# A change to a kernel

A Trainium2 kernel in Tile. Each change is traced through the code before it is run; then its result is given, and at the end why.

## The inputs

From the reference program:

~~~python
kernel_name = 'mk_conv_preact_d2_conv_nchw32_f4a4f8'
def setup_inputs(seed: int = 0):
    np.random.seed(seed)
    _w = jnp.asarray
    def _rec_inputs():
        import jax
        import jax.numpy as jnp
        _gk = jax.random.key(seed)
        x = 0.007807 + 0.1251 * jax.random.normal(jax.random.fold_in(_gk, 1), (32, 32, 128, 128), jnp.float32)
        return x
    x = _rec_inputs()
    def _L0_conv_setup():
        import jax, jax.numpy as jnp
        import numpy as np
        NUM_ITER = 5
        B_S, C, N_C = (32, 32, 128)
        key = jax.random.key(seed)
        X = jax.random.normal(key, (B_S, C, N_C, N_C), dtype=jnp.float32)
        A = jnp.einsum('bcij,bckj->bcik', X, X) / N_C
        A = A + 0.001 * jnp.eye(N_C, dtype=jnp.float32)
        return {'A': A}
    _L0_conv_all = _L0_conv_setup()
    _L0_conv_in = {k: v for k, v in _L0_conv_all.items() if k in ()}
    del _L0_conv_all
    def _L1_conv_setup():
        import jax, jax.numpy as jnp
        import numpy as np
        M1 = 32
        M2 = 32
        key = jax.random.key(seed)
        k1, k2, k3 = jax.random.split(key, 3)
        in_ch, out_ch = (32, 32)
        scale = 1.0 / (in_ch * out_ch)
        x = jax.random.normal(k1, (8, in_ch, 256, 256), dtype=jnp.float32)
        weights1 = scale * jax.random.uniform(k2, (in_ch, out_ch, M1, M2), dtype=jnp.float32)
        weights2 = scale * jax.random.uniform(k3, (in_ch, out_ch, M1, M2), dtype=jnp.float32)
        return {'x': x, 'weights1': weights1, 'weights2': weights2}
    _L1_conv_all = _L1_conv_setup()
    _L1_conv_in = {k: v for k, v in _L1_conv_all.items() if k in ('weights1', 'weights2', )}
    del _L1_conv_all
    return {
        "x": x,
        "L1_conv_weights1": _L1_conv_in["weights1"],
        "L1_conv_weights2": _L1_conv_in["weights2"],
    }
~~~

## The kernel

This version passes the check below.

~~~python
from contextlib import ExitStack
import concourse.bass as bass
import concourse.tile as tile
from concourse import mybir
from concourse.masks import make_identity
from concourse._compat import with_exitstack
F32 = mybir.dt.float32
AF = mybir.ActivationFunctionType
ALU = mybir.AluOpType
AX = mybir.AxisListType
PSUM = bass.MemoryType.PSUM
DRAM = bass.MemoryType.DRAM
P = 128
B = 32
C = 32
G = 16
LANES, LESS = 7, 4
FAR, NEAR = 20 / 7, 13 / 4
GROUPS = (21, 8, 3)
QA = 3 + 12 ** (1 / 3)
QR = 2 * QA - 9
QD = 39 / QA
EYE = 36 / 16
QS = EYE / QD
MS = -QA * QS
FIRST = GROUPS[0] - 1
NB = 8
EPS = 1e-5
K = 64
KK = 16
L = 32
T_FW = slice(0, 64)
T_FH = slice(64, 192)
T_IH = slice(192, 320)
T_IW = slice(320, 576)
T_COLS = 576
@with_exitstack
def conv_preact_kernel(
    ctx: ExitStack,
    tc: tile.TileContext,
    x: bass.AP,
    xt_in: bass.AP,
    wk: bass.AP,
    table: bass.AP,
    out: bass.AP,
):
    nc = tc.nc
    const = ctx.enter_context(tc.tile_pool(name="const", bufs=1))
    dram = ctx.enter_context(tc.tile_pool(name="dram", bufs=1, space=DRAM))
    tab = const.tile([P, T_COLS], F32, name="tab")
    nc.sync.dma_start(out=tab, in_=table)
    ident = const.tile([P, P], F32, name="ident")
    make_identity(nc, ident)
    eye1 = const.tile([P, 1, P], F32, name="eye")
    nc.vector.tensor_scalar_mul(eye1[:, 0, :], ident, EYE)
    eye = eye1.to_broadcast([P, 4, P])
    avg_mean = const.tile([P, P], F32, name="avg_mean")
    nc.vector.memset(avg_mean, -1.0 / 512)
    avg_v = const.tile([P, 1], F32, name="avg_v")
    nc.vector.memset(avg_v, 0.5 / (P * P))
    avg_0 = const.tile([P, 1], F32, name="avg_0")
    nc.vector.memset(avg_0, -P * P / 256)
    mid = [dram.tile([P, C, P], F32, name=f"mid{b}", tag=f"mid{b}") for b in range(B)]
    xs, od = [], []
    for i, n in enumerate(GROUPS):
        few = n <= NB
        shape = [KK // 2, P, n, 64] if few else [KK, P, B, 32]
        xs.append(dram.tile(shape, F32, name=f"xs{i}", tag=f"xs{i}"))
        shape = [KK, 4, 32, 8 * C] if few else [KK, 4, B, L * C]
        od.append(dram.tile(shape, F32, name=f"od{i}", tag=f"od{i}"))
    where = [(i, b) for i, n in enumerate(GROUPS) for b in range(n)]
    stp = ctx.enter_context(tc.tile_pool(name="stp", bufs=3))
    up = ctx.enter_context(tc.tile_pool(name="up", bufs=1))
    sp = ctx.enter_context(tc.tile_pool(name="sp", bufs=1))
    small = ctx.enter_context(tc.tile_pool(name="small", bufs=1))
    phase = ctx.enter_context(ExitStack())
    sets = phase.enter_context(tc.tile_pool(name="sets", bufs=1))
    ps8 = ctx.enter_context(tc.tile_pool(name="ps8", bufs=8, space=PSUM))
    first = ExitStack()
    early = first.enter_context(tc.tile_pool(name="early", bufs=1, side="right"))
    modes = inv = None
    diags, plain = [], []
    def change():
        nonlocal modes, inv, early
        first.close()
        early = None
        modes = ctx.enter_context(tc.tile_pool(name="modes", bufs=1, side="right"))
        inv = ctx.enter_context(tc.tile_pool(name="inv", bufs=1, side="right"))
        for i in range(2):
            diags.append(modes.tile([P, 2048], F32, name=f"diag{i}"))
            plain.append(modes.tile([P, 1024], F32, name=f"plain{i}"))
    tail = False
    def page(name):
        return modes.tile([P, 1024], F32, tag="page", name=name, bufs=3)
    def bank():
        return ps8.tile([P, 4, P], F32, tag="ps", name="ps")
    def root(v, n, tag, f=1.0):
        s0 = small.tile([P, n], F32, tag=f"{tag}_s0", name=f"{tag}_s0")
        nc.scalar.activation(s0, v, AF.Sqrt, scale=1.0 / (f * f))
        q = small.tile([P, n], F32, tag=f"{tag}_q", name=f"{tag}_q")
        nc.vector.reciprocal(q, s0)
        nc.vector.tensor_mul(q, q, v)
        nc.vector.scalar_tensor_tensor(q, q, 1.0 / (f * f), s0, ALU.mult, ALU.add)
        s = small.tile([P, n], F32, tag=f"{tag}_s", name=f"{tag}_s", bufs=2)
        nc.vector.tensor_scalar_mul(s, q, 0.5 * f)
        return s
    def moments(st, tag):
        per = st.shape[1] // G
        f = st.rearrange("p (g c) (e t) -> p g (c e) t", c=per, t=3)
        ms = small.tile([P, G], F32, tag=f"{tag}_ms", name=f"{tag}_ms")
        nc.vector.tensor_reduce(ms, f[:, :, :, 1], AX.X, ALU.add)
        yield
        pm = bank()[:, 0, 0:G]
        nc.tensor.matmul(pm, avg_mean, ms, start=True, stop=True)
        nm = small.tile([P, G], F32, tag=f"{tag}_nm", name=f"{tag}_nm", bufs=2)
        nc.vector.tensor_scalar_mul(nm, pm, 2 / per)
        d = small.tile([P, G, 2 * per], F32, tag=f"{tag}_d", name=f"{tag}_d")
        nc.vector.tensor_tensor(
            d, f[:, :, :, 1], nm[:, :, None].to_broadcast([P, G, 2 * per]), ALU.add
        )
        nc.vector.tensor_mul(d, d, d)
        nc.vector.scalar_tensor_tensor(d, d, 128.0 / per, f[:, :, :, 2], ALU.mult, ALU.add)
        return ms, nm, d
    kept = tc.keep_in_program_order
    def prep(b, made):
        st = small.tile([P, C, 6], F32, tag="a_st", name=f"a_st{b}", bufs=2)
        tiles = []
        def load(i):
            t = stp.tile([P, 4, P], F32, tag="xs", name=f"xs{b}_{i}")
            kept(nc.scalar.dma_start(out=t, in_=xt_in[b, :, 4 * i : 4 * i + 4, :]))
            tiles.append(t)
        for i in range(3):
            load(i)
        yield
        for i in range(C // 4):
            for c in range(4):
                nc.vector.bn_stats(st[:, 4 * i + c, :], tiles[i][:, c, :])
            yield
            if i + 3 < C // 4:
                load(i + 3)
        _, nm, d = yield from moments(st, "a")
        q = small.tile([P, C], F32, tag="a_qs", name=f"a_qs{b}")
        nc.vector.tensor_reduce(
            q, d.rearrange("p g (c e) -> p (g c) e", e=2), AX.X, ALU.add
        )
        yield
        pq = bank()[:, 0, 0:C]
        nc.tensor.matmul(pq, avg_mean, q, start=True, stop=True)
        v = small.tile([P, C + G], F32, tag="a_v", name=f"a_v{b}")
        nc.vector.tensor_scalar_mul(v[:, 0:C], pq, -512 / (P * P))
        yield
        vg = small.tile([P, G], F32, tag="a_vg", name=f"a_vg{b}")
        nc.vector.tensor_reduce(
            vg, v[:, 0:C].rearrange("p (g c) -> p g c", c=2), AX.X, ALU.add
        )
        nc.vector.tensor_scalar(v[:, C:], vg, 0.5, EPS, ALU.mult, ALU.add)
        s = root(v, C + G, "a_r")
        iv = small.tile([P, C + G], F32, tag="a_inv", name=f"a_inv{b}")
        nc.vector.reciprocal(iv, s)
        yield
        sc = small.tile([P, C], F32, tag="a_sc", name=f"a_sc{b}", bufs=2)
        nc.vector.tensor_scalar_mul(sc, iv[:, 0:C], MS / P)
        n = small.tile([P, G, 2], F32, tag="a_n", name=f"a_n{b}")
        nc.vector.tensor_tensor(
            n,
            s[:, 0:C].rearrange("p (g c) -> p g c", c=2),
            iv[:, C:, None].to_broadcast([P, G, 2]),
            ALU.mult,
        )
        nn = small.tile([P, C], F32, tag="a_nn", name=f"a_nn{b}")
        nc.vector.tensor_scalar_mul(
            nn, n.rearrange("p g c -> p (g c)"), P * (1.5 / EYE) ** 2
        )
        sn = root(nn, C, "a_t")
        scr = small.tile([P, C], F32, tag="a_scr", name=f"a_scr{b}", bufs=2)
        nc.vector.tensor_scalar_mul(scr, sc, QR * QS / MS)
        off = small.tile([P, G, 2], F32, tag="a_off", name=f"a_off{b}", bufs=2)
        nc.vector.tensor_tensor(
            off,
            scr.rearrange("p (g c) -> p g c", c=2),
            nm[:, :, None].to_broadcast([P, G, 2]),
            ALU.mult,
        )
        off = off.rearrange("p g c -> p (g c)")
        offm = small.tile([P, C], F32, tag="a_offm", name=f"a_offm{b}", bufs=2)
        nc.vector.tensor_scalar_mul(offm, off, MS / (QR * QS))
        made[b] = (nm, sc, offm, sn, scr, off)
        yield
    rooms = dict(b=(6, 2), xt=(10, 5), x=(4, 3), r=(4, 3), v=(3, 3), w=(3, 3), q=(3, 3), y=(4, 3))
    rooms.update(m=(3, 3), mb=(2, 1), t=(3, 2), y4=(2, 2), turn=(0, 3))
    turns = dict.fromkeys(rooms, 0)
    def four(tag, far):
        n, more = rooms[tag]
        if far:
            turns[tag] += 1
            if turns[tag] % (n + more) >= n:
                return early.tile([P, 4, P], F32, tag=tag + "_early", name=tag, bufs=more)
        return sets.tile([P, 4, P], F32, tag=tag, name=tag, bufs=n)
    def taken(ps, tag, far, f=1.0):
        t = four(tag, far)
        if f == 1.0:
            nc.scalar.copy(t, ps)
        else:
            nc.scalar.mul(t, ps, f)
        return t
    def plus(ps, f, t, tag, far):
        s = four(tag, far)
        nc.vector.scalar_tensor_tensor(s, ps, f, t, ALU.mult, ALU.add)
        return s
    def blocks(t):
        return t.rearrange("p c x -> p (c x)").rearrange("p (a c j) -> p a c j", a=4, c=4)
    def plus_eye(mb, far):
        r = four("r", far)
        if far:
            nc.gpsimd.tensor_tensor(
                blocks(r).rearrange("p a c j -> p c a j"),
                mb.rearrange("p c (a j) -> p c a j", a=4),
                eye.rearrange("p c (a j) -> p c a j", a=4),
                ALU.add,
            )
        else:
            nc.gpsimd.tensor_tensor(r, mb, eye, ALU.add)
        return r
    def products(lhsT, rhs):
        ps = bank()
        for j in range(4):
            nc.tensor.matmul(ps[:, j, :], lhsT[:, j], rhs[:, j], start=True, stop=True)
        return ps
    def transposed(t):
        ps = bank()
        for j in range(4):
            nc.tensor.transpose(ps[:, j, :], t[:, j, :], ident)
        return ps
    def is_far(b):
        return 0 < b < FIRST
    raw = {}
    def fetch(b, g):
        xt, t = four("xt", is_far(b)), four("b", is_far(b))
        kept(nc.scalar.dma_start(out=t, in_=x[b, :, 4 * g : 4 * g + 4, :]))
        kept(nc.scalar.dma_start(out=xt, in_=xt_in[b, :, 4 * g : 4 * g + 4, :]))
        raw[b, g] = xt, t
    norms = []
    def staged(b, g, nm, sc, offm, sn, scr, off):
        m = four("x", is_far(b))
        xt, mb = raw.pop((b, g))
        def on_scalar(t, x, offset, scale, c):
            c = slice(c, c + 1)
            kept(
                nc.scalar.activation(t, x, AF.Identity, bias=offset[:, c], scale=scale[:, c])
            )
        for j in range(4):
            c = 4 * g + j
            if j < 2 or not is_far(b):
                kept(
                    nc.gpsimd.tensor_scalar(
                        m[:, j, :],
                        xt[:, j, :],
                        nm[:, c // 2 : c // 2 + 1],
                        sc[:, c : c + 1],
                        ALU.add,
                        ALU.mult,
                    )
                )
            else:
                on_scalar(m[:, j, :], xt[:, j, :], offm, sc, c)
            on_scalar(mb[:, j, :], mb[:, j, :], off, scr, c)
            yield
        ready.append((xt, m, mb, plus_eye(mb, is_far(b))))
        yield
    def quartic(m, mb, r, far):
        v = plus(products(mb, m), -1 / (QA * QR * QS), m, "v", far)
        if far:
            t = four("turn", far)
            nc.vector.transpose(blocks(t), v.rearrange("p c (b i) -> p b c i", b=4))
            held = dram.tile([P, 512], F32, name="turn", tag="turn", bufs=8)
            kept(nc.sync.dma_start(out=held, in_=t.rearrange("p c x -> p (c x)")))
            yield
            w = four("w", far)
            wb = blocks(w).rearrange("p a c j -> p a (c j)")
            for b in range(4):
                rows = slice(32 * b, 32 * b + 32)
                src = held[:, P * b : P * b + P].rearrange("(a i) x -> i a x", a=4)
                kept(nc.sync.dma_start(out=wb[rows], in_=src))
            yield
            yield
            nc.gpsimd.tensor_tensor(w, w, r, ALU.add)
            w = blocks(w).rearrange("p a c j -> p c a j")
        else:
            yield
            w = plus(transposed(v), 1.0, r, "w", far)
        yield
        q = plus(products(v, w), 1 / (16 * QS * QS), eye, "q", far)
        yield
        if far:
            yield
        return q
    def newton(g, sn, xt, m, mb, r, far):
        q = yield from quartic(m, mb, r, far)
        y = taken(products(q, m), "y", far, 1 / MS)
        yield
        m = taken(products(q, y), "m", far, MS)
        yield
        mb = taken(transposed(m), "mb", far, QR * QS / MS)
        r = plus_eye(mb, far)
        yield
        q = yield from quartic(m, mb, r, far)
        pw, py = products(q, m), products(q, y)
        w, y = taken(pw, "t", far, 1 / MS), four("y4", far)
        for j in range(4):
            c = 4 * g + j
            nc.scalar.mul(y[:, j, :], py[:, j, :], sn[:, c : c + 1])
        yield
        t = plus(products(w, q), -0.5 * EYE / 1.5, eye, "t", far)
        yield
        if far:
            yield
        nc.vector.tensor_tensor(xt, products(t, y), xt, ALU.add)
        yield
    folds = {}
    settled = []
    def settle(b, g, st, xt):
        kept(nc.sync.dma_start(out=mid[b][:, 4 * g : 4 * g + 4, :], in_=xt))
        if g % 2 == 0:
            folds[b, g // 2] = sets.tile([P, 8, P], F32, tag="fold", name=f"fold{b}_{g}", bufs=3)
        f = folds[b, g // 2][:, 4 * (g % 2) : 4 * (g % 2) + 4, :]
        for half, op in enumerate((ALU.add, ALU.subtract)):
            nc.gpsimd.tensor_tensor(
                f[:, :, 64 * half : 64 * half + 64], xt[:, :, 0:64], xt[:, :, 64:128], op
            )
        for j in range(2):
            nc.vector.bn_stats(
                st[:, 2 * g + j, :], xt[:, 2 * j : 2 * j + 2, :].rearrange("p c h -> p (c h)")
            )
        settled.append((b, g))
        yield
    def forward(b, q, u):
        fs = [folds.pop((b, 2 * q + i)) for i in range(2)]
        ps = bank()
        out = ps.rearrange("p j x -> p (j x)").rearrange("p (c h) -> p c h", h=64)
        cos, sin = (slice(T_FW.start + 32 * i, T_FW.start + 32 * i + 32) for i in range(2))
        for i in (1, 0):
            rows = slice(64 * i + 32, 64 * i + 64)
            kept(
                nc.tensor.matmul(
                    out[rows, :, 1:64], tab[:, sin], fs[i][:, :, 65:128], start=True, stop=True
                )
            )
            rows = slice(64 * i, 64 * i + 32)
            kept(
                nc.tensor.matmul(out[rows], tab[:, cos], fs[i][:, :, 0:64], start=True, stop=True)
            )
        for i in (1, 0):
            rows = slice(64 * i + 32, 64 * i + 64)
            kept(
                nc.tensor.matmul(
                    out[rows, :, 0], tab[:, cos], fs[i][:, :, 64], start=True, stop=True
                )
            )
        sw = sp.tile([P, 4, P], F32, tag="sp", name="sw", bufs=2)
        nc.scalar.copy(sw, ps)
        yield
        ps = transposed(sw)
        for i in range(2):
            c = 8 * q + 4 * i
            nc.scalar.copy(
                u[:, :, :, c : c + 4].rearrange("h s l c -> h (s l) c"),
                ps[:, :, 64 * i : 64 * i + 64].rearrange("h c m -> h m c"),
            )
        yield
    def spectrum(b, u, st):
        uv = u.rearrange("h s (t e l) c -> h s e t (l c)", e=2, l=4)
        ps = [bank() for _ in range(2)]
        for s in range(2):
            for i in range(2):
                for e in range(2):
                    rows = slice(64 * i, 64 * i + 64)
                    nc.tensor.matmul(
                        ps[i][64 * e : 64 * e + 64, 0:2, :],
                        tab[rows, T_FH.start + s * K : T_FH.start + (s + 1) * K],
                        uv[rows, s, e],
                        start=(s == 0),
                        stop=(s == 1),
                    )
        z = sp.tile([P, 4, P], F32, tag="sp", name="z", bufs=2)
        for i in range(2):
            nc.scalar.copy(
                z.rearrange("p t (l i c) -> p (t l) i c", i=2, c=G)[:, :, i, :],
                ps[i].rearrange("p a x -> p (a x)")[:, 0:256].rearrange("p (m c) -> p m c", c=G),
            )
        yield
        ms, _, d = yield from moments(st, "b")
        yield
        q = small.tile([P, G], F32, tag="b_qs", name=f"b_qs{b}")
        nc.vector.tensor_reduce(q, d, AX.X, ALU.add)
        qr = small.tile([P, 8, G], F32, tag="b_qr", name=f"b_qr{b}")
        nc.vector.tensor_copy(qr, q[:, None, :].to_broadcast([P, 8, G]))
        mr = small.tile([P, 2, G], F32, tag="b_mr", name=f"b_mr{b}")
        nc.vector.tensor_copy(mr, ms[:, None, :].to_broadcast([P, 2, G]))
        yield
        pv = bank()[:, 0, :]
        nc.tensor.matmul(
            pv[:, 0:1], qr.rearrange("p l g -> p (l g)"), avg_v, start=True, stop=True
        )
        nc.tensor.matmul(
            pv[0:C, 1:2], mr.rearrange("p c g -> p (c g)"), avg_0, start=True, stop=True
        )
        v = small.tile([P, 2], F32, tag="b_v", name=f"b_v{b}")
        nc.vector.tensor_scalar(v[:, 0:1], pv[:, 0:1], 1.0, EPS, ALU.mult, ALU.add)
        nc.vector.tensor_copy(v[0:C, 1:2], pv[0:C, 1:2])
        yield
        s = root(v[:, 0:1], 1, "b_r", 256.0)
        r = small.tile([P, 1], F32, tag="b_inv", name=f"b_inv{b}")
        nc.vector.reciprocal(r, s)
        yield
        ps = transposed(z)
        spec = sp.tile([P, 4, P], F32, tag="sp", name=f"spec{b}", bufs=2)
        spec = spec.rearrange("p a x -> p (a x)").rearrange("p (k q t) -> p k q t", q=4, t=8)
        nc.scalar.activation(
            spec.rearrange("p k q t -> p t (k q)"),
            ps.rearrange("p t (e k) -> p (t e) k", e=2),
            AF.Identity,
            scale=r,
        )
        nc.vector.scalar_tensor_tensor(
            spec[0:C, 0, 0, 0:1], v[0:C, 1:2], r[0:C], spec[0:C, 0, 0, 0:1], ALU.mult, ALU.add
        )
        yield
        i, j = where[b]
        kept(
            nc.sync.dma_start(
                out=xs[i][:, :, j, :].rearrange("k p m -> p k m"),
                in_=spec.rearrange("p (k e) q t -> p k (e q t)", e=KK // xs[i].shape[0]),
            )
        )
        yield
    def wide_products(i):
        n = GROUPS[i]
        wts = [t.rearrange("p (l q t o) -> p l q t o", l=4, q=4, t=4) for t in diags]
        xks = [t.rearrange("p (b m) -> p b m", b=B) for t in plain]
        def load(step):
            kk, h = divmod(step, 2)
            for l4 in range(4):
                rows = slice(32 * l4, 32 * l4 + 32)
                kept(nc.sync.dma_start(out=wts[h][rows, l4], in_=wk[kk, rows, h]))
            if not h:
                kept(nc.sync.dma_start(out=xks[kk % 2][:, 0:n, :], in_=xs[i][kk, :, 0:n, :]))
        def store(kk, om):
            kept(
                nc.sync.dma_start(
                    out=od[i][kk].rearrange("q b x -> (q b) x"),
                    in_=om,
                )
            )
        for t in diags + plain:
            nc.gpsimd.memset(t, 0.0)
        load(0)
        load(1)
        done = None
        for step in range(2 * KK):
            yield
            kk, h = divmod(step, 2)
            wt, xk = wts[h], xks[kk % 2]
            if not h:
                om = page(f"om{i}_{kk}")
            pm = bank()
            for t in range(4):
                for q in range(4):
                    nc.tensor.matmul(
                        pm[32 * q : 32 * q + 32, t, :],
                        xk[:, :, 8 * q + 4 * h + t],
                        wt[:, :, q, t, :],
                        start=True,
                        stop=True,
                    )
            nc.scalar.copy(
                om.rearrange("p (o l) -> p o l", l=L)[:, :, 16 * h : 16 * h + 16],
                pm.rearrange("p t (l o) -> p o (t l)", l=4),
            )
            if done and not h:
                store(*done)
            if h:
                done = kk, om
            if step + 2 < 2 * KK:
                load(step + 2)
        store(*done)
        yield
    def small_products(i):
        n = GROUPS[i]
        parts = [slice(32 * q, 32 * q + 4 * n) for q in range(4)] if n < NB else [slice(0, P)]
        size = 4 * n * 64
        xks = [
            t[:, size * j : size * j + size].rearrange("p (b m) -> p b m", m=64)
            for t in diags
            for j in range(2048 // size)
        ]
        wts = [t.rearrange("p (e q t o) -> p e q t o", e=2, q=4, t=4) for t in plain] + late_wts
        def load_weights(kk):
            if kk < 2 or not late:
                kept(nc.sync.dma_start(out=wts[kk % len(wts)], in_=wk[kk]))
        def load_spectra(k2):
            for l4 in range(4):
                rows = slice(32 * l4, 32 * l4 + 32)
                kept(
                    nc.sync.dma_start(
                        out=xks[k2 % len(xks)][rows, n * l4 : n * l4 + n, :],
                        in_=xs[i][k2, rows, 0:n, :],
                    )
                )
        def store(k2, om):
            for rows in parts:
                kept(
                    nc.sync.dma_start(
                        out=od[i][2 * k2 : 2 * k2 + 2].rearrange("e q b x -> (q b) e x")[rows],
                        in_=om.rearrange("p (e x) -> p e x", e=2)[rows],
                    )
                )
        for t in diags:
            nc.gpsimd.memset(t, 0.0)
        for kk in range(2):
            load_weights(kk)
        for k2 in range(len(xks)):
            load_spectra(k2)
        done = None
        for kk in range(KK):
            yield
            k2, e = divmod(kk, 2)
            wt, xk = wts[kk % len(wts)], xks[k2 % len(xks)]
            if not e:
                pm = bank()
            for t in range(8):
                for q in range(4):
                    nc.tensor.matmul(
                        pm[32 * q : 32 * q + 4 * n, 2 * e + t // 4, 32 * (t % 4) : 32 * (t % 4) + 32],
                        xk[:, :, 32 * e + 8 * q + t],
                        wt[:, t // 4, q, t % 4, :],
                        start=True,
                        stop=True,
                    )
            if kk + len(wts) < KK:
                load_weights(kk + len(wts))
            if done and not e:
                store(*done)
            if e:
                om = page(f"om{i}_{k2}")[:, 0:512]
                for j, rows in enumerate(parts):
                    copy = nc.vector.tensor_copy if j % 2 else nc.scalar.copy
                    copy(om[rows], pm.rearrange("p a x -> p (a x)")[rows])
                done = k2, om
                if k2 + len(xks) < KK // 2:
                    load_spectra(k2 + len(xks))
        store(*done)
        yield
    obs = {}
    yts = {}
    def load_products(b):
        if b < B and b not in obs:
            g, n = where[b]
            few = GROUPS[g] <= NB
            ob = page(f"or{b}") if few else inv.tile([P, 1024], F32, tag="ob", name=f"ob{b}", bufs=2)
            if few:
                src, dst = od[g][:, :, n : 4 * GROUPS[g] : GROUPS[g], :].rearrange("k q l x -> (k q) l x"), "p (l x) -> p l x"
            else:
                src, dst = od[g][:, :, n, :].rearrange("k q x -> (k q) x"), "p (l x) -> p (l x)"
            for e in range(2):
                kept(nc.sync.dma_start(out=ob[64 * e : 64 * e + 64].rearrange(dst, l=4), in_=src))
            obs[b] = ob
    def load_input(b, e):
        if b >= B or (b, e) in yts:
            return
        yts[b, e] = []
        for i in range(2):
            o = 16 * e + 8 * i
            turn = len(yts) + i
            if late and turn % 2:
                y = late[0].tile([P, 8, P], F32, tag="yt_late", name=f"yt{b}_{o}", bufs=8)
            else:
                y = inv.tile([P, 8, P], F32, tag="yt", name=f"yt{b}_{o}", bufs=6)
            kept(nc.sync.dma_start(out=y, in_=mid[b][:, o : o + 8, :]))
            yts[b, e].append(y)
    stores = []
    def store():
        while stores:
            b, o, y = stores.pop(0)
            kept((nc.scalar if tail else nc.sync).dma_start(out=out[b, :, o : o + 8, :], in_=y))
    sums = []
    def unfold():
        while sums:
            b, o, y, d = sums.pop(0)
            engine = nc.vector if tail and o % 16 else nc.gpsimd
            for half, op in enumerate((ALU.subtract, ALU.add)):
                yh = y[:, :, 64 * half : 64 * half + 64]
                engine.tensor_tensor(yh, yh, d, op)
            stores.append((b, o, y))
    def inverse(b):
        more = where[b][1] < GROUPS[where[b][0]] - 1
        load_products(b)
        load_input(b, 0)
        yield
        ob = obs[b]
        if GROUPS[where[b][0]] <= NB:
            ob = inv.tile([P, 1024], F32, tag="ob", name=f"ob{b}", bufs=2)
            nc.scalar.copy(
                ob.rearrange("p (o t l) -> p o t l", t=8, l=4),
                obs[b].rearrange("p (l t o) -> p o t l", l=4, t=8),
            )
        ob = ob.rearrange("p (e j m) -> p e j m", e=2, j=4)
        if more:
            load_products(b + 1)
        pg = [bank() for _ in range(2)]
        for j in range(4):
            for e in range(2):
                rows = slice(64 * e, 64 * e + 64)
                nc.tensor.matmul(
                    pg[e][:, j, :], ob[rows, e, j, :], tab[rows, T_IH], start=True, stop=True
                )
        gts = []
        for e in range(2):
            gts.append(inv.tile([P, 4, P], F32, tag="gt", name=f"gt{b}_{e}", bufs=3))
            nc.scalar.copy(gts[e], pg[e])
        unfold()
        yield
        for e in range(2):
            store()
            py = [bank().rearrange("p j x -> p (j x)") for _ in range(4)]
            py = [p.rearrange("p (s c h) -> p s c h", s=2, h=64) for p in py]
            cos, sin = (slice(T_IW.start + P * i, T_IW.start + P * i + P) for i in range(2))
            for s, table, h, g in (
                (0, cos, slice(0, 64), slice(0, 64)),
                (1, sin, slice(1, 64), slice(65, 128)),
                (1, cos, slice(0, 1), slice(64, 65)),
            ):
                for i in range(4):
                    rows = slice(32 * i, 32 * i + 32)
                    nc.tensor.matmul(
                        py[i][:, s, :, h],
                        tab[rows, table],
                        gts[e][rows, :, g],
                        start=True,
                        stop=True,
                    )
            d = page(f"d{b}_{e}").rearrange("p (c h) -> p c h", h=64)
            for i in range(2):
                for j in range(2):
                    n = 2 * (1 - i) + j
                    nc.scalar.copy(d[:, 4 * n : 4 * n + 4, :], py[n][:, 1])
                for j in range(2):
                    y = yts[b, e][i][:, 4 * j : 4 * j + 4, :]
                    y = y.rearrange("p c (s h) -> p c s h", s=2)
                    half = py[2 * i + j][:, 0, :, None, :].to_broadcast([P, 4, 2, 64])
                    nc.vector.tensor_tensor(y, half, y, ALU.add)
                unfold()
                sums.append((b, 16 * e + 8 * i, yts[b, e][i], d[:, 8 * i : 8 * i + 8, :]))
                if not i:
                    yield
            if not e:
                load_input(b, 1)
            elif more:
                load_input(b + 1, 0)
            yield
        if not more:
            unfold()
            yield
            store()
    made = {}
    preps = []
    posts = []
    specs = []
    prods = []
    backs = []
    def step(queue):
        if queue and next(queue[0], queue) is queue:
            queue.pop(0)
    late = []
    late_wts = []
    lanes = [None] * LANES
    due = 0
    todo = [(b, g) for b in range(B) for g in range(C // 4)]
    fetches = list(todo)
    stages = list(todo)
    ready = []
    ended = {}
    def stage():
        b, g = stages.pop(0)
        if g == 0:
            while b not in made:
                step(preps)
            if b + 1 < B:
                preps.append(prep(b + 1, made))
        norms.append(staged(b, g, *made[b]))
        if fetches:
            fetch(*fetches.pop(0))
    def end(b, g, xt):
        if g == 0:
            u = up.tile([P, 2, L, G], F32, tag="u", name=f"u{b}")
            st = small.tile([P, G, 6], F32, tag="b_st", name=f"b_st{b}", bufs=2)
            ended[b] = (u, st)
        u, st = ended[b]
        posts.append(settle(b, g, st, xt))
        if g % 4 == 3:
            posts.append(forward(b, g // 4, u))
        if g == C // 4 - 1:
            posts.append(last(b, u, st))
    def last(b, u, st):
        specs.append(spectrum(b, u, st))
        i, n = where[b]
        if n == GROUPS[i] - 1:
            specs.append(follow(i))
        return
        yield
    def follow(i):
        prods.append((small_products if GROUPS[i] <= NB else wide_products)(i))
        backs.append(finish(prods))
        for b in range(B):
            if where[b][0] == i:
                backs.append(inverse(b))
        yield
    def finish(queue):
        while queue:
            yield
    preps.append(prep(0, made))
    fetch(*fetches.pop(0))
    stage()
    fetch(*fetches.pop(0))
    rounds = 0
    while todo or any(lanes) or posts or specs or prods or backs:
        tail = not todo and not any(lanes)
        if early and len(settled) >= FIRST * (C // 4):
            change()
        if tail and not posts and not late:
            phase.close()
            late.append(ctx.enter_context(tc.tile_pool(name="late", bufs=1)))
            for kk in range(2, KK):
                late_wts.append(late[0].tile([P, 2, 4, 4, C], F32, name=f"wt{kk}_late"))
                nc.gpsimd.dma_start(out=late_wts[-1], in_=wk[kk])
        for i in range(LANES):
            step(norms)
            far = todo and is_far(todo[0][0])
            room = lanes[i] is None and (far or LANES - lanes.count(None) < LESS)
            if todo and room and rounds >= due:
                due = max(due, rounds - 1) + (FAR if far else NEAR)
                while norms:
                    step(norms)
                b, g = todo.pop(0)
                xt = ready[0][0]
                lanes[i] = (b, g, xt, newton(g, made[b][3], *ready.pop(0), far))
                if stages:
                    stage()
            if lanes[i] is not None:
                b, g, xt, steps = lanes[i]
                if next(steps, lanes) is lanes:
                    lanes[i] = None
                    end(b, g, xt)
            if i == 1:
                step(preps)
            if i == 2 or tail:
                step(specs)
            if i == 3 or tail:
                step(posts)
            if i == 0 or tail:
                step(prods)
            if i == 0 and (rounds % 5 or len(ended) > B - 6) or tail and not (posts or specs):
                step(backs)
        rounds += 1
def _order():
    import numpy as np
    return np.concatenate([np.arange(65), np.arange(127, 64, -1)])
def _table():
    import numpy as np
    k = np.concatenate([np.arange(32), np.arange(96, 128)]).reshape(4, KK).T.reshape(K)
    n = _order()
    row = 2 * np.pi * (np.outer(n, k) % P) / P
    col = 2 * np.pi * (np.outer(n, np.arange(L)) % P) / P
    t = np.zeros((P, T_COLS))
    t[:, T_FW] = np.concatenate([np.cos(col), np.sin(col)], 1)
    half = np.concatenate([np.cos(row), -np.sin(row)], 1)[0:64]
    half[0] = np.concatenate([k % 2 == 0, k % 2 == 1])
    t[:, T_FH] = np.tile(half, (2, 1))
    half = np.concatenate([np.cos(row)[0:64], np.sin(row)[0:64]])
    half[0], half[64] = k % 2 == 0, -(k % 2)
    t[:, T_IH] = np.tile(half.T, (2, 1))
    t[:, T_IW] = np.tile(np.concatenate([np.cos(col).T, np.sin(col).T], 1) / (P * P), (4, 1))
    return t.astype(np.float32)
_OUT = (B, P, C, P)
def kernel(**inputs):
    import numpy as np
    import concourse.bacc as bacc
    from concourse.bass_utils import run_bass_kernel_spmd
    nc = bacc.Bacc("TRN2", target_bir_lowering=False, num_devices=1)
    order = _order()
    x = np.asarray(inputs["x"])[:, :, order][..., order]
    w = np.stack([np.asarray(inputs[f"L1_conv_weights{i}"]) for i in (1, 2)])
    w = w.reshape(2, G, 2, 2, 4, 4, 2, KK, 2, 4, 4).transpose(7, 10, 2, 1, 8, 0, 6, 9, 3, 5, 4)
    arrays = {
        "in_x": np.ascontiguousarray(x.transpose(0, 2, 1, 3)),
        "in_xt": np.ascontiguousarray(x.transpose(0, 3, 1, 2)),
        "in_wk": np.ascontiguousarray(w).reshape(KK, P, 2, 4, 4, C),
        "in_table": _table(),
    }
    aps = {
        n: nc.dram_tensor(n, a.shape, mybir.dt.from_np(a.dtype), kind="ExternalInput").ap()
        for n, a in arrays.items()
    }
    args = [aps[f"in_{n}"] for n in ("x", "xt", "wk", "table")]
    args.append(nc.dram_tensor("out", _OUT, F32, kind="ExternalOutput").ap())
    with tile.TileContext(nc) as tc:
        conv_preact_kernel(tc, *args)
    r = run_bass_kernel_spmd(nc, [arrays], core_ids=[0])
    out = np.empty((B, C, P, P), np.float32)
    out[:, :, order[:, None], order[None, :]] = r.results[0]["out"].transpose(0, 2, 3, 1)
    return out
~~~

## The check

Each version is built for the chip and then run in the instruction-level simulator with its race detector on. The run must end, and the outputs must be finite and agree with the reference within bounds. A version can fail by a data race, a semaphore race, a deadlock, NaN or inf, wrong values, a read of memory that it has not written, or a refusal by the build. The simulator fills memory that was never written with NaN and refuses most reads of bytes that still belong to an earlier tile. Tile gives a tile its slot at its first write; tiles of one tag take their slots in the order in which the code first writes them, while other ready work may be reordered; a deadlock over slots is found when the kernel is built.

## Change 1, to the kernel above

~~~diff
--- before.py
+++ after.py
@@ -14,8 +14,8 @@
 B = 32
 C = 32
 G = 16
-LANES, LESS = 7, 4
-FAR, NEAR = 20 / 7, 13 / 4
+LANES, LESS = 9, 5
+FAR, NEAR = 27 / 9, 25 / 5
 GROUPS = (21, 8, 3)
 QA = 3 + 12 ** (1 / 3)
 QR = 2 * QA - 9
@@ -101,7 +101,7 @@
         nc.vector.reciprocal(q, s0)
         nc.vector.tensor_mul(q, q, v)
         nc.vector.scalar_tensor_tensor(q, q, 1.0 / (f * f), s0, ALU.mult, ALU.add)
-        s = small.tile([P, n], F32, tag=f"{tag}_s", name=f"{tag}_s", bufs=2)
+        s = small.tile([P, n], F32, tag=f"{tag}_s", name=f"{tag}_s", bufs=3)
         nc.vector.tensor_scalar_mul(s, q, 0.5 * f)
         return s
     def moments(st, tag):
@@ -186,8 +186,8 @@
         nc.vector.tensor_scalar_mul(offm, off, MS / (QR * QS))
         made[b] = (nm, sc, offm, sn, scr, off)
         yield
-    rooms = dict(b=(6, 2), xt=(10, 5), x=(4, 3), r=(4, 3), v=(3, 3), w=(3, 3), q=(3, 3), y=(4, 3))
-    rooms.update(m=(3, 3), mb=(2, 1), t=(3, 2), y4=(2, 2), turn=(0, 3))
+    rooms = dict(b=(5, 2), xt=(10, 5), x=(4, 3), r=(5, 2), v=(3, 3), w=(3, 2), q=(3, 2), y=(4, 3))
+    rooms.update(m=(3, 3), mb=(2, 2), t=(3, 2), y4=(2, 2), turn=(0, 4))
     turns = dict.fromkeys(rooms, 0)
     def four(tag, far):
         n, more = rooms[tag]
@@ -267,53 +267,54 @@
             yield
         ready.append((xt, m, mb, plus_eye(mb, is_far(b))))
         yield
-    def quartic(m, mb, r, far):
+    def quartic(m, mb, r, far, wide):
         v = plus(products(mb, m), -1 / (QA * QR * QS), m, "v", far)
         if far:
             t = four("turn", far)
-            nc.vector.transpose(blocks(t), v.rearrange("p c (b i) -> p b c i", b=4))
+            form = "p c (b i) -> p b c i" if wide else "p c (i b) -> p b c i"
+            nc.vector.transpose(blocks(t), v.rearrange(form, b=4))
             held = dram.tile([P, 512], F32, name="turn", tag="turn", bufs=8)
             kept(nc.sync.dma_start(out=held, in_=t.rearrange("p c x -> p (c x)")))
-            yield
+            yield from rest
             w = four("w", far)
             wb = blocks(w).rearrange("p a c j -> p a (c j)")
-            for b in range(4):
-                rows = slice(32 * b, 32 * b + 32)
-                src = held[:, P * b : P * b + P].rearrange("(a i) x -> i a x", a=4)
-                kept(nc.sync.dma_start(out=wb[rows], in_=src))
-            yield
-            yield
+            if wide:
+                for b in range(4):
+                    rows = slice(32 * b, 32 * b + 32)
+                    src = held[:, P * b : P * b + P].rearrange("(a i) x -> i a x", a=4)
+                    kept(nc.sync.dma_start(out=wb[rows], in_=src))
+            else:
+                src = held.rearrange("(a i) (b x) -> (i b) a x", a=4, b=4)
+                kept(nc.sync.dma_start(out=wb, in_=src))
+            yield from rest
             nc.gpsimd.tensor_tensor(w, w, r, ALU.add)
             w = blocks(w).rearrange("p a c j -> p c a j")
         else:
-            yield
+            yield from rest
             w = plus(transposed(v), 1.0, r, "w", far)
-        yield
+        yield from rest
         q = plus(products(v, w), 1 / (16 * QS * QS), eye, "q", far)
-        yield
-        if far:
-            yield
+        yield from rest
         return q
+    rest = (None, None)
     def newton(g, sn, xt, m, mb, r, far):
-        q = yield from quartic(m, mb, r, far)
+        q = yield from quartic(m, mb, r, far, False)
         y = taken(products(q, m), "y", far, 1 / MS)
-        yield
+        yield from rest
         m = taken(products(q, y), "m", far, MS)
-        yield
+        yield from rest
         mb = taken(transposed(m), "mb", far, QR * QS / MS)
         r = plus_eye(mb, far)
-        yield
-        q = yield from quartic(m, mb, r, far)
+        yield from rest
+        q = yield from quartic(m, mb, r, far, True)
         pw, py = products(q, m), products(q, y)
         w, y = taken(pw, "t", far, 1 / MS), four("y4", far)
         for j in range(4):
             c = 4 * g + j
             nc.scalar.mul(y[:, j, :], py[:, j, :], sn[:, c : c + 1])
-        yield
+        yield from rest
         t = plus(products(w, q), -0.5 * EYE / 1.5, eye, "t", far)
-        yield
-        if far:
-            yield
+        yield from rest
         nc.vector.tensor_tensor(xt, products(t, y), xt, ALU.add)
         yield
     folds = {}
@@ -668,7 +669,7 @@
     prods = []
     backs = []
     def step(queue):
-        if queue and next(queue[0], queue) is queue:
+        while queue and next(queue[0], queue) is queue:
             queue.pop(0)
     late = []
     late_wts = []
@@ -735,8 +736,9 @@
         for i in range(LANES):
             step(norms)
             far = todo and is_far(todo[0][0])
-            room = lanes[i] is None and (far or LANES - lanes.count(None) < LESS)
-            if todo and room and rounds >= due:
+            under_way = [is_far(lane[0]) for lane in lanes if lane]
+            room = far or under_way.count(False) + 0.6 * under_way.count(True) < LESS
+            if lanes[i] is None and todo and room and rounds >= due:
                 due = max(due, rounds - 1) + (FAR if far else NEAR)
                 while norms:
                     step(norms)
@@ -756,9 +758,9 @@
                 step(specs)
             if i == 3 or tail:
                 step(posts)
-            if i == 0 or tail:
+            if i == 0 and rounds % 3 or tail:
                 step(prods)
-            if i == 0 and (rounds % 5 or len(ended) > B - 6) or tail and not (posts or specs):
+            if i == 0 and rounds % 2 or tail and not (posts or specs):
                 step(backs)
         rounds += 1
 def _order():
~~~

### Trace

1. The diff, in order.
- `LANES, LESS` become 9, 5; `FAR, NEAR` become 3 and 5 rounds.
- `root`: tag `{tag}_s` gets 3 slots.
- `rooms`: sets `b` 6→5, `r` 4→5; early `r`, `w`, `q` lose one, `mb`, `turn` gain one. `m` stays (3, 3).
- `quartic`: a `wide` flag; the narrow form reads `v` with step 4 and loads `w` in one DMA.
- `yield` becomes `yield from rest`, with `rest = (None, None)`.
- `step` uses `while`.
- The lane test weighs a far lane 0.6 against `LESS`.
- `prods` and `backs` are stepped at other rounds.

2. Does the narrow transpose still give v transposed? With "p c (i b) -> p b c i", column 4i+b of row 32a+r goes to t[32a+i, b, c, r]. `held` has row 32a+i and offset 128b+32c+r. The load "(a i) (b x) -> (i b) a x" has i step 512 and b step 128, count 4, which merge into 128 partitions of step 128. Partition 4i+b gets [a, c, r], the layout of `blocks(w)`. Partitions stay in dim 0 and x is contiguous, as the Trainium skill's DMA page asks. Values match; `wb` is fully written.

3. `rest` is assigned after `quartic` is defined but before any call, and a tuple can be iterated anew each time. Each occurrence gives two None yields, and `next(steps, lanes) is lanes` stays false on None. Closed.

4. Space in bytes per partition. const 3848, stp 6144, up 4096, sp 4096, small 7264, sets 47·2048 + 12288 = 108544: together 133992. Early is 35·2048 = 71680, total 205672. After `change()`, modes 36864 and inv 38912 give 209768. The usable size is about 212992, and padding the few tiny tiles adds about 200 bytes. It fits.

5. `while` in `step`: a finished generator is popped and the next advanced once. `finish` still ends only with `prods` empty, after the last `store`, so `inverse` is traced after the `od` writes. Closed.

6. Is `sn` overwritten or blocked? `sn` of block b is last read at step 22 of lane (b,7). prep(b+2) allocates its `a_t_s` about 14 rounds after that lane's start, so three are live and three slots exist. Closed.

7. Step numbers by hand. Far: v 0, w 2, add 4, q 6, y 8, m 10, mb 12, v 14, w 16, add 18, q 20, `pw`/`py` 22, t 24, xt 26, end at 27. Near: v 0, w 2, q 4, y 6, m 8, transposed(m) 10, v 12, w 14, q 16, `pw` 18, t 20, xt 22. The second `m` is read by `products(q, m)` at far step 22 or near step 18.

8. First trips, near to far. Near items 0..7 start at 0, 5, ..., 35; item 8 at 40, then 43, 46. m5 lives 33–43, m6 38–48, m7 43–53, m8 is wanted at 50 (m5 is free), m9 at 53 (m6 is free). m10..m12 go early. Tag `y`: y8 at 48 needs y4, free at 38. `v`: item 7's second at 47 needs v8, free at 46. These close.

9. Middle trips, far steady state. A lane is busy 28 rounds, so starts are 3 apart with one gap of 4 in nine. `m` lives 12 rounds: about 4 or 5 of 6. `y` lives 14: 4 or 5 of 7. `xt` is fetched three starts ahead, about 37 rounds to settling: 13 of 15. `w` and `q` live 4 rounds at two per 3: at most 4 of 5. Closed.

10. Last far trip, to near. Far items are 8..159, so the `m` turn is item minus 7: items 157, 158, 159 have turns 150, 151, 152, modulo 6 equal to 0, 1, 2. All are below 3, so all three sit in `sets`, tag `m`, with 3 slots. Item 160 (b = 20) is near and must use that same tag.

11. When does item 160 start? The new room test with eight far lanes gives 0.6·8 = 4.8 < 5, true as soon as one of nine lanes is empty. With S = start of 157, 158 and 159 start near S+3 and S+6, and 160 at S+9 or S+10. `stage` adds no rounds, since it steps `preps` on the spot. Under the old test, fewer than four lanes of seven could be busy, so item 160 waited for item 156 to end, about S+17, past the old `pw` step of 157 at S+15.

12. Now m160 is wanted at start+8, S+17 or S+18. m157 was allocated at S+10, m158 at S+13, m159 at S+16; none is released before its `products(q, m)`, for m157 at S+22. Could the scheduler simply run item 157 ahead? Not by itself a deadlock: the copy into m160 can wait while other work goes on.

13. The bank order decides it. `bank()` gives every PSUM tile tag "ps". At start+10, S+19 or S+20, the code calls `transposed(m)` for item 160; that bank's first write is a transpose reading m160. The banks of `pw` and `py` for item 157 come later, at S+22, and tiles of one tag are first written in code order. So `pw` of 157 waits for the transpose of m160, which waits for the copy into m160, which waits for a slot. m158 and m159 are released later still, at S+25 and S+28, also through later "ps" banks. The cycle is closed whichever free bank or slot the allocator would choose.

14. Remaining: `y160`, wanted at S+15, takes the slot of item 154, released near S+13. Near `xt` of item 167 needs item 157, and item 164 starts only with at most one far lane left. These do not meet the fault first.

15. Weighing: the layout, space and generator changes hold. The far-to-near handover leaves four `m` tiles for three slots, with the release behind the shared "ps" order. It follows from fixed round counts, so the build should find a slot deadlock before anything is run.

Verdict before the run: it deadlocks (chance of passing: 7 in 100).

### Result

The version deadlocked.

~~~text
DeadlockException: Deadlock detected!
Tile m_22717 (needed by I-22718, InstActivation from kernel.py::204) is waiting for a slot of tag 'm' (without tag= or offset=, a tile's tag is its name) of pool 'sets' (bufs=3); all of that tag's slots are held by m_22350, m_22526, m_22637.
If the tiles on a line above must be live at the same time, raise bufs= for their tag or give some of them another tag.
  line 807, in kernel: with tile.TileContext(nc) as tc:
~~~

## Trying a fix

Steps 10 to 13 of the trace found this fault. `m_22717` is the tile wanted by item 160; `m_22350`, `m_22526` and `m_22637` are those of items 157, 158 and 159, which fill the three slots of tag 'm' in pool 'sets'.

~~~diff
--- before.py
+++ after.py
@@ -188,5 +188,5 @@
         yield
     rooms = dict(b=(5, 2), xt=(10, 5), x=(4, 3), r=(5, 2), v=(3, 3), w=(3, 2), q=(3, 2), y=(4, 3))
-    rooms.update(m=(3, 3), mb=(2, 2), t=(3, 2), y4=(2, 2), turn=(0, 4))
+    rooms.update(m=(3, 4), mb=(2, 2), t=(3, 2), y4=(2, 2), turn=(0, 4))
     turns = dict.fromkeys(rooms, 0)
     def four(tag, far):
~~~

Turns 150 to 152 modulo 7 give 3, 4, 5, so items 157 to 159 go early. `sets` then holds 154 to 156; 154 releases at S+13, before item 160 asks at S+17 or S+18. Early grows by 2048 bytes to a total of 207720, below the 209768 after `change()`. Other tags, recounted at the handover, have room or tie. A hidden fault in the new `prods` and `backs` stepping remains the main risk. Chance of passing: 80 in 100.

The patched version passed the check.

The run confirms that the slot deadlock is gone; the patched version was not run on a chip. The item numbers, stated as fact in the try, come from the round count, since the message names none. The patch cures the fault and alters only the early count of `m`, so all else in the change stays; the `early` pool grows by 2048 bytes. It rests on the remainders modulo 7. A weight of at least 0.625, with which eight far lanes would no longer pass the room test and item 160 would start later, is another place, untried.

## Why change 1 failed

The deciding rule is the check's own: tiles of one tag are first written in code order. It makes item 157's `pw` bank wait behind item 160's `transposed(m)`, though the two items share no data. Before the change, the test `LANES - lanes.count(None) < LESS` protected these lines: it held item 160 back until item 157 had passed its `pw` step and could free its `m`.

On a chip. The build stops while the instructions are being ordered, so no program exists and nothing reaches a chip.

The trace in hindsight. Steps 10 to 13 decided it and hold, and the space sum of step 4 recounts to 209768 bytes.

The result confirms the tag, the pool and three holders, but not the item numbers. The pass of the patched version shows that the doubts about space, the narrow transpose and `while` in `step` were no faults under this check.

To carry over. When lane counts, start intervals or yields change in a kernel whose tag is split between two pools by a turn count, list which pool the last split items use and compare their release rounds with the first unsplit item's request, including banks of a shared tag requested in between.
